# Software pipelining of the expert FFN across ScalarE, VectorE and TensorE: the gate/up products run further ahead, and the per-batch tail and prologue are reordered to match

A Trainium2 kernel in raw Bass, reviewed for correctness before it was run.

## The reference

~~~python
import numpy as np
import jax
import jax.numpy as jnp
def _softmax(x, axis=-1):
    return jax.nn.softmax(x, axis=axis)
def _gelu(x):
    return jax.nn.gelu(x, approximate=True)
def _silu(x):
    return jax.nn.silu(x)
def _sigmoid(x):
    return jax.nn.sigmoid(x)
def _layernorm(x, axis=-1, eps=1e-05):
    m = jnp.mean(x, axis=axis, keepdims=True)
    v = jnp.var(x, axis=axis, keepdims=True)
    return (x - m) / jnp.sqrt(v + eps)
def _scatter_add(tgt, idx, src, axis=0):
    return tgt.at[idx].add(src)
def _segment_sum(src, seg, n):
    return jax.ops.segment_sum(src, seg, n)
kernel_name = 'mk_flamingo_gated_d1_seqx_r8_43eec0'
def setup_inputs(seed: int=0):
    np.random.seed(seed)
    _w = jnp.asarray
    def _rec_inputs():
        import jax
        import jax.numpy as jnp
        _rk = jax.random.key(seed)
        x = 2.818e-05 + 1 * jax.random.normal(jax.random.fold_in(_rk, 1), (4, 256, 256), jnp.float32)
        _lenS = 256 - jax.random.randint(jax.random.fold_in(_rk, 7), (4,), 0, max(1, 256 // 4) + 1, jnp.int32)
        _lenS2 = 256 - jax.random.randint(jax.random.fold_in(_rk, 8), (4,), 0, max(1, 256 // 4) + 1, jnp.int32)
        _ctx_1024P = jax.random.normal(jax.random.fold_in(_rk, 11), (4, 16, 128), jnp.float32)
        _ctx_1024c = jax.random.dirichlet(jax.random.fold_in(_rk, 511), 0.3 * jnp.ones((16,), jnp.float32), (4, 256))
        _ctx_1024t = jnp.einsum('bsk,bkd->bsd', _ctx_1024c, _ctx_1024P)
        _ctx_1024t = _ctx_1024t * jax.lax.rsqrt(jnp.mean(jnp.square(_ctx_1024t)) + 1e-12) * 0.953939
        ctx_1024 = 7.22013e-05 + 1.00017 * (_ctx_1024t + 0.3 * jax.random.normal(jax.random.fold_in(_rk, 611), (4, 256, 128), jnp.float32))
        _g = jax.random.normal(jax.random.fold_in(_rk, 9001), (2, 1), jnp.float32)
        _g = jnp.sign(_g) * jnp.maximum(jnp.abs(_g), 1.0) + (_g == 0) * 1.0
        g_xattn = _g[0]
        g_ffn = _g[1]
        return (x, ctx_1024, g_xattn, g_ffn)
    x, ctx_1024, g_xattn, g_ffn = _rec_inputs()
    def _L0_xattn_setup():
        import jax, jax.numpy as jnp
        import numpy as np
        B_, L_, D_MODEL = (4, 256, 128)
        D_STATE, D_CONV, EXPAND = (16, 4, 2)
        D_INNER = EXPAND * D_MODEL
        DT_RANK = (D_MODEL + 15) // 16
        def silu(x):
            return x * jax.nn.sigmoid(x)
        key = jax.random.key(seed)
        ks = jax.random.split(key, 10)
        f32 = jnp.float32
        hidden_states = jax.random.normal(ks[0], (B_, L_, D_MODEL), dtype=f32)
        z = jax.random.normal(ks[1], (B_, D_INNER, L_), dtype=f32)
        in_proj_w = jax.random.normal(ks[2], (D_INNER, D_MODEL), dtype=f32) * 0.02
        conv_w = jax.random.normal(ks[3], (D_INNER, 1, D_CONV), dtype=f32) * 0.1
        conv_b = jax.random.normal(ks[4], (D_INNER,), dtype=f32) * 0.02
        x_proj_w = jax.random.normal(ks[5], (DT_RANK + 2 * D_STATE, D_INNER), dtype=f32) * 0.02
        dt_proj_w = jax.random.uniform(ks[6], (D_INNER, DT_RANK), dtype=f32, minval=-DT_RANK ** (-0.5), maxval=DT_RANK ** (-0.5))
        dt = jnp.exp(jax.random.uniform(ks[7], (D_INNER,), dtype=f32, minval=np.log(0.001), maxval=np.log(0.1)))
        dt_proj_b = jnp.log(jnp.expm1(dt))
        A_log = jnp.log(jnp.broadcast_to(jnp.arange(1, D_STATE + 1, dtype=f32), (D_INNER, D_STATE)))
        D = jnp.ones((D_INNER,), f32)
        return {'hidden_states': hidden_states, 'z': z, 'in_proj_w': in_proj_w, 'conv_w': conv_w, 'conv_b': conv_b, 'x_proj_w': x_proj_w, 'dt_proj_w': dt_proj_w, 'dt_proj_b': dt_proj_b, 'A_log': A_log, 'D': D}
    _L0_xattn_all = _L0_xattn_setup()
    _L0_xattn_in = {k: v for k, v in _L0_xattn_all.items() if k in ('in_proj_w', 'conv_w', 'conv_b', 'x_proj_w', 'dt_proj_w', 'dt_proj_b', 'A_log', 'D')}
    del _L0_xattn_all
    def _L0_ffn_setup():
        import jax, jax.numpy as jnp
        import numpy as np
        TOP_K = 8
        def _masked_routing(router_logits):
            T, E = router_logits.shape
            sel_w, sel_e = jax.lax.top_k(router_logits, TOP_K)
            sel_w = jax.nn.softmax(sel_w.astype(jnp.float32), axis=1)
            rows = jnp.arange(T)[:, None]
            masked = jnp.zeros((T, E), dtype=jnp.float32).at[rows, sel_e].set(sel_w)
            count = jnp.zeros((E,), dtype=jnp.int32).at[sel_e.reshape(-1)].add(1)
            return (masked, count)
        key = jax.random.key(seed)
        k1, k2, k3, k4, k5 = jax.random.split(key, 5)
        B, S, H, E, I = (1, 256, 256, 32, 96)
        return {'hidden_states': jax.random.normal(k1, (B, S, H), dtype=jnp.float32), 'gate_w': jax.random.normal(k2, (E, H), dtype=jnp.float32) * H ** (-0.5), 'w_gate_proj': jax.random.normal(k3, (E, I, H), dtype=jnp.float32) * H ** (-0.5), 'w_up_proj': jax.random.normal(k4, (E, I, H), dtype=jnp.float32) * H ** (-0.5), 'w_down_proj': jax.random.normal(k5, (E, H, I), dtype=jnp.float32) * I ** (-0.5)}
    _L0_ffn_all = _L0_ffn_setup()
    _L0_ffn_in = {k: v for k, v in _L0_ffn_all.items() if k in ('gate_w', 'w_gate_proj', 'w_up_proj', 'w_down_proj')}
    del _L0_ffn_all
    return {'x': x, 'ctx_1024': ctx_1024, 'g_xattn': g_xattn, 'g_ffn': g_ffn, 'L0_xattn_in_proj_w': _L0_xattn_in['in_proj_w'], 'L0_xattn_conv_w': _L0_xattn_in['conv_w'], 'L0_xattn_conv_b': _L0_xattn_in['conv_b'], 'L0_xattn_x_proj_w': _L0_xattn_in['x_proj_w'], 'L0_xattn_dt_proj_w': _L0_xattn_in['dt_proj_w'], 'L0_xattn_dt_proj_b': _L0_xattn_in['dt_proj_b'], 'L0_xattn_A_log': _L0_xattn_in['A_log'], 'L0_xattn_D': _L0_xattn_in['D'], 'L0_ffn_gate_w': _L0_ffn_in['gate_w'], 'L0_ffn_w_gate_proj': _L0_ffn_in['w_gate_proj'], 'L0_ffn_w_up_proj': _L0_ffn_in['w_up_proj'], 'L0_ffn_w_down_proj': _L0_ffn_in['w_down_proj']}
def reference(x, ctx_1024, g_xattn, g_ffn, L0_xattn_in_proj_w, L0_xattn_conv_w, L0_xattn_conv_b, L0_xattn_x_proj_w, L0_xattn_dt_proj_w, L0_xattn_dt_proj_b, L0_xattn_A_log, L0_xattn_D, L0_ffn_gate_w, L0_ffn_w_gate_proj, L0_ffn_w_up_proj, L0_ffn_w_down_proj):
    import jax
    import jax.numpy as jnp
    def _L0_xattn_ref(hidden_states, z, in_proj_w, conv_w, conv_b, x_proj_w, dt_proj_w, dt_proj_b, A_log, D):
        import jax, jax.numpy as jnp
        import numpy as np
        B_, L_, D_MODEL = (4, 256, 128)
        D_STATE, D_CONV, EXPAND = (16, 4, 2)
        D_INNER = EXPAND * D_MODEL
        DT_RANK = (D_MODEL + 15) // 16
        def silu(x):
            return x * jax.nn.sigmoid(x)
        Bsz, L, _ = hidden_states.shape
        d_inner, _, d_conv = conv_w.shape
        dt_rank = dt_proj_w.shape[1]
        d_state = A_log.shape[1]
        x = jnp.einsum('bld,ed->bel', hidden_states, in_proj_w)
        xc = jax.lax.conv_general_dilated(x, conv_w, window_strides=(1,), padding=[(d_conv - 1, 0)], feature_group_count=d_inner, dimension_numbers=('NCH', 'OIH', 'NCH'))
        x = silu(xc + conv_b[None, :, None])
        x_dbl = jnp.einsum('bdl,ed->bel', x, x_proj_w)
        dt_low, Bm, Cm = jnp.split(x_dbl, [dt_rank, dt_rank + d_state], axis=1)
        dt = jnp.einsum('brl,dr->bdl', dt_low, dt_proj_w)
        dt = jax.nn.softplus(dt + dt_proj_b[None, :, None])
        A = -jnp.exp(A_log)
        dt_t = jnp.moveaxis(dt, -1, 0)
        B_t = jnp.moveaxis(Bm, -1, 0)
        C_t = jnp.moveaxis(Cm, -1, 0)
        u_t = jnp.moveaxis(x, -1, 0)
        def step(state, inp):
            d, b, c, u = inp
            dA = jnp.exp(d[..., None] * A)
            state = state * dA + (d * u)[..., None] * b[:, None, :]
            y = jnp.einsum('bdn,bn->bd', state, c)
            return (state, y)
        state0 = jnp.zeros((Bsz, d_inner, d_state), x.dtype)
        _, ys = jax.lax.scan(step, state0, (dt_t, B_t, C_t, u_t))
        y = jnp.moveaxis(ys, 0, 2)
        y = y + D[None, :, None] * x
        y = y * silu(z)
        return jnp.swapaxes(y, 1, 2)
    def _L0_ffn_ref(hidden_states, gate_w, w_gate_proj, w_up_proj, w_down_proj):
        import jax, jax.numpy as jnp
        import numpy as np
        TOP_K = 8
        def _masked_routing(router_logits):
            T, E = router_logits.shape
            sel_w, sel_e = jax.lax.top_k(router_logits, TOP_K)
            sel_w = jax.nn.softmax(sel_w.astype(jnp.float32), axis=1)
            rows = jnp.arange(T)[:, None]
            masked = jnp.zeros((T, E), dtype=jnp.float32).at[rows, sel_e].set(sel_w)
            count = jnp.zeros((E,), dtype=jnp.int32).at[sel_e.reshape(-1)].add(1)
            return (masked, count)
        B, S, H = hidden_states.shape
        x = hidden_states.reshape(-1, H)
        router_logits = x @ gate_w.T
        masked_w, _count = _masked_routing(router_logits)
        g = jnp.einsum('th,eih->tei', x, w_gate_proj)
        u = jnp.einsum('th,eih->tei', x, w_up_proj)
        h = jax.nn.silu(g) * u
        h = h * masked_w[:, :, None]
        out = jnp.einsum('tei,ehi->th', h, w_down_proj)
        return out.reshape(B, S, H)
    x = x + jnp.tanh(g_xattn[0]) * _L0_xattn_ref(ctx_1024, _layernorm(x, axis=-1), L0_xattn_in_proj_w, L0_xattn_conv_w, L0_xattn_conv_b, L0_xattn_x_proj_w, L0_xattn_dt_proj_w, L0_xattn_dt_proj_b, L0_xattn_A_log, L0_xattn_D)
    x = x + jnp.tanh(g_ffn[0]) * _L0_ffn_ref(_layernorm(x, axis=-1), L0_ffn_gate_w, L0_ffn_w_gate_proj, L0_ffn_w_up_proj, L0_ffn_w_down_proj)
    return x
_drawn_inputs = setup_inputs
def setup_inputs(seed=0):
    import zlib
    import numpy as np
    out = dict(_drawn_inputs(seed))
    spreads = {'L0_xattn_D': (1.0, 0.6)}
    factors = {'ctx_1024': 4.004,
     'L0_xattn_in_proj_w': 3.955,
     'L0_xattn_conv_w': 3.94,
     'L0_xattn_conv_b': 6.547,
     'L0_xattn_x_proj_w': 8.0,
     'L0_xattn_dt_proj_w': 8.0,
     'L0_xattn_dt_proj_b': 8.0,
     'L0_xattn_A_log': 8.0,
     'L0_ffn_gate_w': 8.0,
     'L0_ffn_w_gate_proj': 8.0,
     'L0_ffn_w_up_proj': 8.0,
     'L0_ffn_w_down_proj': 8.0}
    for name, (base, spread) in spreads.items():
        noise = np.random.default_rng([zlib.crc32(name.encode()), seed]).standard_normal(out[name].shape)
        drawn = base * np.exp(spread * noise) if base else spread * noise
        out[name] = jnp.asarray(drawn.astype(out[name].dtype))
    for name, factor in factors.items():
        out[name] = (out[name] * factor).astype(out[name].dtype)
    return out
~~~

## The kernel before

This version passed the check below.

Parts that the change does not touch are left out, as marked.

~~~python
from contextlib import ExitStack
import concourse.bass as bass
from concourse import mybir
F32 = mybir.dt.float32
F16 = mybir.dt.float16
BF16 = mybir.dt.bfloat16
ALU = mybir.AluOpType
ACT = mybir.ActivationFunctionType
P = 128
B = 4
L = 256
DM = 128
H = 2
NS = 16
TAPS = 4
RANK = 8
E = 32
TOP = 8
UNITS = 96
M = E * UNITS // P
HL = H * L
PARTS = 3 * 32
LP = TAPS - 1 + L
STEPS = NS // 2
PAIRS = M // 2
CHUNKS = 8
CT = M // CHUNKS
POOL_CHUNKS = 6
EPS = 1e-5
AHEAD = 1
CREDIT = 2
YC = 1 + 2 * STEPS
ON_POOL = 2
SPLITS = 5
COLS = {}
# ... lines 36 to 40 left out
NPACK = _at
def build(nc, ctx_t, x, packed, conv_w, dt_w, sel, esel, w_gu, w_dn, out):
    with ExitStack() as stack:
        def sb(name, shape, dt=F32):
            return stack.enter_context(nc.sbuf_tensor(name, shape, dt))
        def sem(name):
            return stack.enter_context(nc.semaphore(name))
# ... lines 48 to 78 left out
        X = sb("X", [P, 2, 2, H, L])
# ... lines 80 to 112 left out
        ps = stack.enter_context(nc.psum_tensor("ps", [P, 8, 2 * L], F32))
        LG = ps[:, 0, 0:2 * E].rearrange("p (t e) -> p t e", t=2)
        Y = ps[:, 0, :]
        Bp = ps[:, 1, :].rearrange("p (k l) -> p k l", k=2)
        Cp = ps[:, 2, :].rearrange("p (k l) -> p k l", k=2)
        G, U, W = (ps[:, n, :] for n in (3, 4, 5))
        O = ps[:, 6, :]
        Oh = O.rearrange("p (i f) -> p i f", i=2)
        T = ps[:, 7, :].rearrange("p (i f) -> p i f", i=2)
        TW = ps[0:PARTS, 7, 0:L]
# ... lines 123 to 134 left out
        wd_in = sem("wd_in")
        esel_in = sem("esel_in")
        gu_hi = sem("gu_hi")
        gu_lo = sem("gu_lo")
        gu_lo_last = sem("gu_lo_last")
        consts_set = sem("consts_set")
# ... lines 141 to 217 left out
        GROUPS = ((0, 1), (1, B))
        @block.sync
        def _(sp):
# ... lines 221 to 230 left out
            for c in range(2, CHUNKS):
                sp.wait_ge(gu_lo, c - 1)
                sp.dma_start(stage[:, c % 2, :], w_gu[c]).then_inc(gu_in[c % 2], 16)
            sp.dma_start(wd[:, :, :], w_dn).then_inc(wd_in, 16)
            sp.dma_start(eselT[:, :], esel).then_inc(esel_in, 16)
            for b in range(B):
                sp.wait_ge(out_ready, b + 1 + AHEAD)
# ... lines 238 to 240 left out
        def _(pool):
# ... lines 242 to 245 left out
            def split_low(c):
                pool.wait_ge(gu_hi, c + 1)
                for i in range(CT):
                    ins = nc.gpsimd.tensor_tensor(
                        wlo[:, CT * c + i, :, :].rearrange("p w c -> p (w c)"),
                        stage[:, c % 2, i * 4 * P:(i + 1) * 4 * P],
                        whi[:, CT * c + i, :, :].rearrange("p w c -> p (w c)"), ALU.subtract)
                ins.then_inc(gu_lo, 1)
            def skip_term(b):
                pool.wait_ge(yz_ready, 1)
# ... lines 256 to 312 left out
            times_u_rest()
            with pool.Fori(1, B) as b:
                skip_term(b)
                with pool.Fori(0, STEPS - 1, 2) as s:
                    for i in range(2):
                        add_products(b, s + i, i)
                rstd(b)
        @block.scalar
        def _(act):
            act.wait_ge(packed_in, 16)
            nc.scalar.activation(tg[:, :], col("g"), ACT.Tanh).then_inc(tg_ready, 1)
            nc.scalar.activation(Aneg[:, :], col("A_log"), ACT.Exp).then_inc(A_exp, 1)
            def split_high(c):
                act.wait_ge(gu_in[c % 2], 16 * (c // 2 + 1))
                nc.scalar.activation(whi[:, CT * c:CT * c + CT, :, :].rearrange("p m w c -> p (m w c)"),
                                     stage[:, c % 2, :], ACT.Copy).then_inc(gu_hi, 1)
            def channel_tanh(b):
                act.wait_ge(ch_ready, b + 1)
                nc.scalar.activation(th[:, b, :, :], ch(b), ACT.Tanh).then_inc(th_done, 1)
            def keep_projections(b):
                act.wait_ge(low_ready, b + 1)
                if b == 0:
                    act.wait_ge(consts_set, 3)
                else:
                    act.wait_ge(dt_psum, b)
                nc.scalar.activation(dtl[0:RANK, :], plow, ACT.Copy).then_inc(low_kept, 1)
                act.wait_ge(bc_ready, b + 1)
                nc.scalar.activation(bc[:, b, :], pbc, ACT.Copy).then_inc(bc_high, 1)
            def softplus_first(n):
                b0, b1 = GROUPS[n]
                v = ch(0).unsqueeze(1) if n == 0 else ch_rest
                act.wait_ge(dt_psum, b1)
                nc.scalar.activation(ev[:, b0:b1, :, :], v, ACT.Abs).then_inc(abs_done, 1)
                nc.scalar.activation(dt[:, b0:b1, :, :], v, ACT.Relu).then_inc(relu_done, 1)
                act.wait_ge(abs_done, n + 1)
                nc.scalar.activation(ev[:, b0:b1, :, :], ev[:, b0:b1, :, :], ACT.Exp,
                                     scale=-1.0).then_inc(ev_done, 1)
                act.wait_ge(ev_done, n + 1)
                nc.scalar.activation(du[:, b0:b1, :, :], ev[:, b0:b1, :, :], ACT.Copy,
                                     bias=1.0).then_inc(one_ev, 1)
            def softplus_last(n):
                b0, b1 = GROUPS[n]
                act.wait_ge(one_ev, n + 1)
                nc.scalar.activation(th[:, b0:b1, :, :], du[:, b0:b1, :, :], ACT.Ln).then_inc(ln_done, 1)
            def decay(s, b, n0, i):
                act.wait_ge(dA_free, s + 1)
                for k in range(2):
                    for h in range(H):
                        ins = nc.scalar.activation(
                            dA[:, i, k, h, 1:], batch(dt, b)[:, h, 1:], ACT.Exp,
                            scale=Aneg[:, bass.ds(n0 + (h * NS + k), 1)])
                ins.then_inc(dA_ready, 1)
            def tanh(t):
                act.wait_ge(g_ready, t + 1)
                nc.scalar.activation(Tt, G, ACT.Tanh, scale=0.5).then_inc(tanh_done, 1)
            def keep_x2(b):
                act.wait_ge(x2_ready, 1)
                act.wait_ge(x2_ready, b + 1)
                nc.scalar.activation(batch(xs, b), x2[:, :, :], ACT.Copy).then_inc(x2_kept, 1)
            def tokens(b):
                act.wait_ge(xnT_ready, b + 1)
                nc.scalar.activation(xnT[:, :, :], T, ACT.Copy).then_inc(xnT_kept, 1)
                if not (isinstance(b, int) and b == 0):
                    act.wait_ge(up_ready, b * PAIRS)
                nc.scalar.activation(xhi[:, :, :], T, ACT.Copy).then_inc(xhi_ready, 1)
            def exponentials(b):
                act.wait_ge(nmx_ready, b + 1)
                for i in range(2):
                    ins = nc.scalar.activation(ex[:, i, :], lg[:, i, :], ACT.Exp, bias=nmx[:, i:i + 1])
                ins.then_inc(ex_ready, 1)
            channel_tanh(0)
            split_high(0)
            keep_projections(0)
            softplus_first(0)
            softplus_last(0)
            split_high(1)
            channel_tanh(1)
            act.wait_ge(dt_ready, 1)
            decay(0, 0, 0, 0)
            for s in range(STEPS):
                if s + 1 < STEPS:
                    decay(s + 1, 0, 2 * s + 2, (s + 1) % 2)
                if s == 0:
                    keep_projections(1)
                    split_high(2)
                if s == 1:
                    channel_tanh(2)
                    act.wait_ge(zh_ready, B * H)
                    act.wait_ge(rest_done, 1)
                    nc.scalar.activation(ev[:, :, :, :], sz[:, :, :, :], ACT.Tanh).then_inc(tz_done, 1)
                if s == 2:
                    channel_tanh(3)
                    keep_projections(2)
                    split_high(3)
                if s == 3:
                    split_high(4)
                    keep_projections(3)
                if s == 4:
                    act.wait_ge(sz_ready, 2)
                    softplus_first(1)
                if s == 5:
                    softplus_last(1)
                if s == 6:
                    split_high(5)
            split_high(6)
            split_high(7)
            keep_x2(0)
            tokens(0)
            exponentials(0)
            act.wait_ge(dt_ready, 2)
            with act.Fori(1, B) as b:
                with act.Fori(0, STEPS - 1, 2) as s:
                    for i in range(2):
                        tanh((b - 1) * PAIRS + s + i)
                        decay(b * STEPS + s + i, b, 2 * s + 2 * i, i)
                for p in range(STEPS, PAIRS):
                    tanh((b - 1) * PAIRS + p)
                    if p == STEPS + 1:
                        keep_x2(b)
                tokens(b)
                exponentials(b)
            with act.Fori(0, PAIRS) as p:
                tanh(p + (B - 1) * PAIRS)
        @block.vector
        def _(dve):
            for credited, n in ((silu_done, AHEAD), (glu_done, AHEAD), (h_done, AHEAD), (out_ready, AHEAD),
                                (yz_ready, AHEAD), (down_done, CREDIT), (prod_done, CREDIT), (out_sent, 16)):
                dve.sem_inc(credited, n)
            nc.vector.memset(ones[:, :], 1.0).then_inc(consts_set, 1)
            nc.vector.memset(zeros[:, :], 0.0).then_inc(consts_set, 1)
            nc.vector.memset(dtl[:, :], 1.0).then_inc(consts_set, 1)
            dve.wait_ge(packed_in, 16)
            nc.vector.tensor_scalar(hb[:, :], col("conv_b")[0:1, :], 0.5, None, ALU.mult).then_inc(w4_ready, 1)
            dve.wait_ge(cw_in, 16)
            for k in range(TAPS):
                nc.vector.scalar_tensor_tensor(w4[:, k, :], cw[:, k, :], 0.5, col("in_w"), ALU.mult,
                                               ALU.mult).then_inc(w4_ready, 1)
            dve.wait_ge(A_exp, 1)
            nc.vector.tensor_scalar(Aneg[:, :], Aneg[:, :], -1.0, None, ALU.mult).then_inc(A_ready, 1)
            dve.wait_ge(x_in, 16)
            for r in range(B * H):
                nc.vector.bn_stats(st1[:, r, :], xs[:, r // H, r % H, :]).then_inc(stats1, 1)
            dve.wait_ge(stats1, B * H)
            for r in range(B * H):
                nc.vector.bn_aggr(mv1[:, r, :], st1[:, r, :]).then_inc(mean1, 1)
            dve.wait_ge(mean1, B * H)
            nc.vector.tensor_scalar(mv1[:, :, 1], mv1[:, :, 1], EPS, None, ALU.add).then_inc(var1, 1)
            def channel_input(b):
                dve.wait_ge(th_done, b + 1)
                nc.vector.scalar_tensor_tensor(u[:, b, :, :], th[:, b, :, :], 1.0, ch(b), ALU.add,
                                               ALU.mult).then_inc(u_ready, 1)
            def half_z():
                dve.wait_ge(rstd1, 1)
                nc.vector.tensor_scalar(rs1[:, :], rs1[:, :], 0.5, None, ALU.mult).then_inc(half1, 1)
                dve.wait_ge(half1, 1)
                for r in range(B * H):
                    nc.vector.tensor_scalar(sz[:, r // H, r % H, :], xs[:, r // H, r % H, :], mv1[:, r, 0:1],
                                            rs1[:, r:r + 1], ALU.subtract, ALU.mult).then_inc(zh_ready, 1)
            def silu_z0():
                dve.wait_ge(tz_done, 1)
                dve.wait_ge(zh_ready, B * H)
                nc.vector.scalar_tensor_tensor(sz[:, 0, :, :], ev[:, 0, :, :], 1.0, sz[:, 0, :, :], ALU.add,
                                               ALU.mult).then_inc(sz_ready, 1)
            def split_rows(b):
                dve.wait_ge(bc_high, b + 1)
                nc.vector.tensor_tensor(bcr[:, :], pbc, bc[:, b, :], ALU.subtract).then_inc(bc_split, 1)
                dve.wait_ge(bc_split, 4 * b + 1)
                nc.vector.tensor_copy(bc[0:64, b, :], bcr[0:64, :]).then_inc(bc_split, 1)
                dve.wait_ge(bc_split, 4 * b + 2)
                nc.vector.tensor_tensor(bcr[0:32, :], bcr[0:32, :], bc[0:32, b, :], ALU.subtract)\
                    .then_inc(bc_split, 1)
                dve.wait_ge(bc_split, 4 * b + 3)
                nc.vector.tensor_copy(bc[0:32, b, :], bcr[0:32, :]).then_inc(bc_split, 1)
            def group(t, n):
                b0, b1 = GROUPS[n]
                return t[:, b0:b1, :, :].rearrange("p b h l -> p (b h l)")
            def rounding(n):
                dve.wait_ge(one_ev, n + 1)
                nc.vector.scalar_tensor_tensor(group(ev, n), group(du, n), -1.0, group(ev, n), ALU.add,
                                               ALU.subtract).then_inc(rest_done, 1)
            def positive0():
                dve.wait_ge(relu_done, 1)
                dve.wait_ge(rest_done, 1)
                nc.vector.tensor_tensor(group(dt, 0), group(dt, 0), group(ev, 0),
# ... lines 497 to 518 left out
            def product(b, s, i):
# ... lines 520 to 526 left out
                nc.vector.tensor_tensor(
                    Pr[:, i, :, :, :], X[:, i, :, :, :],
                    Cp.unsqueeze(2).to_broadcast([P, 2, H, L]), ALU.mult).then_inc(prod_done, 1)
            def silu(t):
                dve.wait_ge(tanh_done, t + 1)
                dve.wait_ge(glu_done, t + AHEAD)
                nc.vector.scalar_tensor_tensor(At, Tt, 1.0, G, ALU.add,
                                               ALU.mult).then_inc(silu_done, 1)
            def glu(t):
                dve.wait_ge(up_ready, t + 1)
                dve.wait_ge(h_done, t + AHEAD)
                dve.wait_ge(silu_done, t + 1 + AHEAD)
                nc.vector.scalar_tensor_tensor(Ct, U, 0.5, At, ALU.mult, ALU.mult).then_inc(glu_done, 1)
            def weigh(t, q):
                dve.wait_ge(w_ready, t + 1)
                dve.wait_ge(down_done, t + 1)
# ... lines 543 to 554 left out
            def gated_y0():
                dve.wait_ge(y_added, YC)
                nc.vector.tensor_tensor(yz[:, :, :].rearrange("p h l -> p (h l)"), Y,
                                        batch(sz, 0).rearrange("p h l -> p (h l)"), ALU.mult).then_inc(yz_ready, 1)
            def residual(b):
                dve.wait_ge(yT_ready, b + 1)
                if not (isinstance(b, int) and b == 0):
                    dve.wait_ge(x2_kept, b)
                nc.vector.scalar_tensor_tensor(x2[:, :, :], T, tg[:, 0:1], batch(xs, b), ALU.mult,
# ... lines 564 to 569 left out
            def token_variance(b):
# ... lines 571 to 576 left out
                nc.vector.tensor_scalar(mv2[:, :, 1], mv2[:, :, 1], EPS, None, ALU.add).then_inc(var_ready, 1)
            def normalise(b):
                dve.wait_ge(rstd_ready, b + 1)
                for i in range(2):
# ... lines 581 to 610 left out
                nc.vector.reciprocal(rden[:, :], den[:, :]).then_inc(rden_ready, 1)
                dve.wait_ge(rden_ready, b + 1)
                for i in range(2):
                    ins = nc.vector.tensor_scalar(w3[:, i, :, :], em[:, i:i + 1, :].to_broadcast([P, 3, E]),
                                                  rden[:, i:i + 1], None, ALU.mult)
                ins.then_inc(w3_ready, 1)
            def split_routing(b):
                dve.wait_ge(wT_ready, b + 1)
                if not (isinstance(b, int) and b == 0):
                    dve.wait_ge(w_ready, b * PAIRS)
                nc.vector.tensor_copy(ws[:, :], TW).then_inc(split_step, 1)
                dve.wait_ge(split_step, SPLITS * b + 1)
                nc.vector.tensor_tensor(wsr[:, :], TW, ws[:, :], ALU.subtract).then_inc(split_step, 1)
                dve.wait_ge(split_step, SPLITS * b + 2)
                nc.vector.tensor_copy(ws[0:64, :], wsr[0:64, :]).then_inc(split_step, 1)
                dve.wait_ge(split_step, SPLITS * b + 3)
                nc.vector.tensor_tensor(wsr[0:32, :], wsr[0:32, :], ws[0:32, :], ALU.subtract)\
                    .then_inc(split_step, 1)
                dve.wait_ge(split_step, SPLITS * b + 4)
                nc.vector.tensor_copy(ws[0:32, :], wsr[0:32, :]).then_inc(split_step, 1)
            def output(b):
                dve.wait_ge(down_done, (b + 1) * PAIRS + CREDIT)
                dve.wait_ge(x2_kept, b + 1)
                dve.wait_ge(out_sent, 16 * (b + 1))
                nc.vector.scalar_tensor_tensor(ob[:, :, :], Oh, tg[:, 1:2], batch(xs, b), ALU.mult,
                                               ALU.add).then_inc(out_ready, 1)
            channel_input(0)
            half_z()
            split_rows(0)
            rounding(0)
            positive0()
            add_log(0)
            times_u0()
            for i in range(2):
                nc.vector.memset(dA[:, i, :, :, 0:1], 0.0).then_inc(dA_free, 1)
            dve.wait_ge(du_ready, 1)
            drive(0, 0, 0)
            for s in range(STEPS):
                if s in (0, 2, 3):
                    channel_input({0: 1, 2: 2, 3: 3}[s])
                scan(s, s % 2)
                if s == 2:
                    silu_z0()
                if s in (1, 3, 4):
                    split_rows({1: 1, 3: 2, 4: 3}[s])
                if s + 1 < STEPS:
                    drive(s + 1, 0, (s + 1) % 2)
                product(0, s, s % 2)
                if s == STEPS - 3:
                    rounding(1)
                if s == STEPS - 2:
                    add_log(1)
            split_low(POOL_CHUNKS)
            gated_y0()
            residual(0)
            token_stats(0)
            token_variance(0)
            normalise(0)
            split_low(POOL_CHUNKS + 1)
            tokens_low(0)
            largest(0)
            routing(0)
            split_routing(0)
            dve.wait_ge(du_ready, 2)
            with dve.Fori(1, B) as b:
                with dve.Fori(0, STEPS - 1, 2) as s:
                    for i in range(2):
                        t = (b - 1) * PAIRS + s + i
                        silu(t)
                        drive(b * STEPS + s + i, b, i)
                        glu(t)
                        scan(b * STEPS + s + i, i)
                        weigh(t, i)
                        product(b, s + i, i)
                for p in range(STEPS, PAIRS):
                    t = (b - 1) * PAIRS + p
                    silu(t)
                    if p == STEPS + 1:
                        residual(b)
                    glu(t)
                    if p == STEPS:
                        gated_y(b)
                    if p == STEPS + 1:
                        token_stats(b)
                        token_variance(b)
                    if p == STEPS + 2:
                        normalise(b)
                    weigh(t, p % 2)
                tokens_low(b)
                largest(b)
                routing(b)
                split_routing(b)
                output(b - 1)
            with dve.Fori(0, PAIRS, 2) as p:
                for i in range(2):
                    t = p + ((B - 1) * PAIRS + i)
                    silu(t)
                    glu(t)
                    weigh(t, i)
            output(B - 1)
        @block.tensor
        def _(pe):
            mm = nc.tensor.matmul
            def channel_products(b, halves=range(H)):
                pe.wait_ge(ctx_in[b], 16)
                for h in halves:
                    mm(ch(b)[:, h, :], hb[:, h * P:(h + 1) * P], ones[:, :], start=True, stop=False)
                    for k in range(TAPS):
                        if b == 0 and h == 0:
                            pe.wait_ge(w4_ready, k + 2)
                        ins = mm(ch(b)[:, h, :], w4[:, k, h * P:(h + 1) * P], ctxp[:, b, k:k + L],
                                 start=False, stop=(k == TAPS - 1))
                if H - 1 in halves:
                    ins.then_inc(ch_ready, 1)
            def projections(b):
                pe.wait_ge(u_ready, b + 1)
                if b:
                    pe.wait_ge(low_kept, b)
                for h in range(H):
                    ins = mm(plow, col("xw_dt", h * RANK, RANK), u[:, b, h, :], start=(h == 0), stop=(h == 1))
                ins.then_inc(low_ready, 1)
                if b:
                    pe.wait_ge(bc_split, 4 * (b - 1) + 1)
                for h in range(H):
                    ins = mm(pbc, col("xw_bc", h * PARTS, PARTS), u[:, b, h, :], start=(h == 0), stop=(h == 1))
                ins.then_inc(bc_ready, 1)
            def dt_products(b):
                pe.wait_ge(low_kept, b + 1)
                for h in range(H):
                    ins = mm(ch(b)[:, h, :], dtw[:, h * P:(h + 1) * P], dtl[:, :], start=True, stop=True)
                ins.then_inc(dt_psum, 1)
            def rows_to_all(bank, b, row, ready):
                for k in range(2):
                    ins = mm(bank[:, k, :], selT[:, bass.ds(row + k, 1)].to_broadcast([PARTS, P]),
                             bc[:, bass.ds(b, 1), :].rearrange("p o l -> p (o l)"), start=True, stop=True)
                ins.then_inc(ready, 1)
            def b_rows(s, b, n0):
                if not (isinstance(s, int) and s == 0):
                    pe.wait_ge(dbu_done, s)
                rows_to_all(Bp, b, n0, b_ready)
            def c_rows(s, b, n0):
                pe.wait_ge(prod_done, s + CREDIT)
                rows_to_all(Cp, b, n0 + NS, c_ready)
            gate_part = (G, 0, silu_done, g_ready)
            up_part = (U, 1, glu_done, up_ready)
            def gate_up(t, m, parts=(gate_part, up_part)):
                for bank, w, done, ready in parts:
                    pe.wait_ge(done, t + AHEAD)
                    for i in range(2):
                        n = 0
                        for k in range(2):
                            for a, x_part in ((whi, xhi), (whi, xlo), (wlo, xhi)):
                                ins = mm(bank[:, i * L:(i + 1) * L],
                                         a[:, bass.ds(m + i, 1), 2 * w + k, :].rearrange("p o c -> p (o c)"),
                                         x_part[:, k, :], start=(n == 0), stop=(n == 5))
                                n += 1
                    ins.then_inc(ready, 1)
            def routing_rows(t, m):
                pe.wait_ge(h_done, t + AHEAD)
                for i in range(2):
                    ins = mm(W[:, i * L:(i + 1) * L], eselT[:, bass.ds((m + i) * P, P)], ws[:, :],
                             start=True, stop=True)
                ins.then_inc(w_ready, 1)
            def down(t, m, q):
                pe.wait_ge(h_done, t + 1 + AHEAD)
                for i in range(2):
                    for a in range(2):
                        ins = mm(Oh[:, a, :], Ht[:, q, i, a * P:(a + 1) * P],
                                 wd[:, bass.ds(m + i, 1), :].rearrange("p o f -> p (o f)"), start=False,
                                 stop=True, skip_group_check=True)
                ins.then_inc(down_done, 1)
            def start_y():
                pe.wait_ge(y_added, 1 + 2 * ON_POOL)
                pe.wait_ge(relu_done, 1)
                mm(Y, ident, acc[:, :, :].rearrange("p h l -> p (h l)"), start=True, stop=False)
            def add_products(s, i):
                pe.wait_ge(prod_done, s + 1 + CREDIT)
                for k in range(2):
                    mm(Y, ident, Pr[:, i, k, :, :].rearrange("p h l -> p (h l)"), start=False,
                       stop=(s == STEPS - 1 and k == 1)).then_inc(y_added, 1)
            def transpose_y(b):
                pe.wait_ge(yz_ready, b + 1 + AHEAD)
                if not (isinstance(b, int) and b == 0):
                    pe.wait_ge(split_step, SPLITS * b)
                for i in range(2):
                    for h in range(H):
                        ins = nc.tensor.transpose(T[:, i, h * P:(h + 1) * P], yz[:, h, i * P:(i + 1) * P], ident)
                ins.then_inc(yT_ready, 1)
            def transpose_tokens(b):
                pe.wait_ge(xn_ready, b + 1)
                for i in range(2):
                    for k in range(2):
                        ins = nc.tensor.transpose(T[:, k, i * P:(i + 1) * P], xn[:, i, k * P:(k + 1) * P], ident)
                ins.then_inc(xnT_ready, 1)
            def router(b):
                pe.wait_ge(xnT_kept, b + 1)
                for i in range(2):
                    for k in range(2):
                        ins = mm(LG[:, i, :], xnT[:, k, i * P:(i + 1) * P], col("gate", k * E, E),
                                 start=(k == 0), stop=(k == 1))
                ins.then_inc(lg_ready, 1)
            def transpose_routing(b):
                pe.wait_ge(w3_ready, b + 1)
                pe.wait_ge(xlo_ready, b + 1)
                for i in range(2):
                    ins = nc.tensor.transpose(TW[:, i * P:(i + 1) * P],
                                              w3[:, i, :, :].rearrange("p q e -> p (q e)"), ident)
                ins.then_inc(wT_ready, 1)
            def first_routing_rows(b):
                pe.wait_ge(split_step, SPLITS * (b + 1))
                routing_rows(b * PAIRS, 0)
            def clear_out(b):
                pe.wait_ge(out_ready, b + AHEAD)
                mm(O, zeros[:, 0:P], zeros[:, :], start=True, stop=True, skip_group_check=True)
            pe.wait_ge(packed_in, 16)
            pe.wait_ge(consts_set, 1)
            pe.wait_ge(w4_ready, 1)
            channel_products(0)
            projections(0)
            pe.wait_ge(dtw_in, 16)
            dt_products(0)
            channel_products(1)
            channel_products(2, (0,))
            pe.wait_ge(sel_in, 16)
            pe.wait_ge(bc_split, 4)
            b_rows(0, 0, 0)
            for s in range(STEPS):
                c_rows(s, 0, 2 * s)
                if s + 1 < STEPS:
                    b_rows(s + 1, 0, 2 * s + 2)
                if s == 0:
                    projections(1)
                    channel_products(2, (1,))
                if s == 1:
                    dt_products(1)
                    channel_products(3, (0,))
                if s == 2:
                    channel_products(3, (1,))
                    projections(2)
                if s == 3:
                    dt_products(2)
                    projections(3)
                if s == 4:
                    dt_products(3)
                if s == ON_POOL:
                    start_y()
                if s > ON_POOL:
                    add_products(s - 1, (s - 1) % 2)
            add_products(STEPS - 1, (STEPS - 1) % 2)
            transpose_y(0)
            transpose_tokens(0)
            pe.wait_ge(dt_ready, 2)
            router(0)
            pe.wait_ge(gu_lo, 1)
            pe.wait_ge(xlo_ready, 1)
            gate_up(0, 0)
            transpose_routing(0)
            pe.wait_ge(wd_in, 16)
            pe.wait_ge(esel_in, 16)
            clear_out(0)
            first_routing_rows(0)
            pe.wait_ge(bc_split, 4 * B)
            pe.wait_ge(gu_lo, POOL_CHUNKS)
            pe.wait_ge(gu_lo_last, CHUNKS - POOL_CHUNKS)
            with pe.Fori(1, B) as b:
                def slot(s, i, last=False):
                    t = (b - 1) * PAIRS + s
                    c_rows(b * STEPS + s, b, 2 * s)
                    gate_up(t + 1, 2 * s + 2, (gate_part,))
                    if not last:
                        b_rows(b * STEPS + s + 1, b, 2 * s + 2)
                    gate_up(t + 1, 2 * s + 2, (up_part,))
                    routing_rows(t + 1, 2 * s + 2)
                    down(t, 2 * s, i)
                b_rows(b * STEPS, b, 0)
                with pe.Fori(0, STEPS - 3, 2) as s:
                    slot(s, 0)
                    slot(s + 1, 1)
                slot(STEPS - 2, 0)
                slot(STEPS - 1, 1, last=True)
                for p in range(STEPS, PAIRS):
                    t = (b - 1) * PAIRS + p
                    if p < PAIRS - 1:
                        gate_up(t + 1, 2 * p + 2)
                        routing_rows(t + 1, 2 * p + 2)
                    if p == STEPS:
                        transpose_y(b)
                    if p == STEPS + 2:
                        transpose_tokens(b)
                    if p == PAIRS - 1:
                        router(b)
                        pe.wait_ge(xlo_ready, b + 1)
                        gate_up(b * PAIRS, 0)
                        transpose_routing(b)
                    down(t, 2 * p, p % 2)
                first_routing_rows(b)
                clear_out(b)
            with pe.Fori(0, PAIRS - 3, 2) as p:
                for i in range(2):
                    t = p + ((B - 1) * PAIRS + i)
                    m = 2 * p + 2 * i
                    gate_up(t + 1, m + 2)
                    routing_rows(t + 1, m + 2)
                    down(t, m, i)
            gate_up(B * PAIRS - 1, M - 2)
            routing_rows(B * PAIRS - 1, M - 2)
            down(B * PAIRS - 2, M - 4, 0)
            down(B * PAIRS - 1, M - 2, 1)
def kernel(**inputs):
    import numpy as np
    import ml_dtypes
    import concourse.bacc as bacc
    from concourse import mybir as mb
    from concourse.bass_utils import run_bass_kernel_spmd
    a = {k: np.asarray(v) for k, v in inputs.items()}
    def halves(v):
        return v.reshape(H, P, -1).transpose(1, 0, 2).reshape(P, -1)
    xw = a["L0_xattn_x_proj_w"]
    bc_rows = np.tile(xw[RANK:].T, (1, 3))
    packed = np.concatenate([
        a["L0_xattn_in_proj_w"].T, np.tile(a["L0_xattn_conv_b"][None, :], (P, 1)), halves(a["L0_xattn_D"][:, None]),
        halves(a["L0_xattn_A_log"]), halves(bc_rows), halves(xw[:RANK].T), halves(a["L0_ffn_gate_w"].T),
        np.tile(np.concatenate([a["g_xattn"], a["g_ffn"]])[None, :], (P, 1)),
        np.eye(P, dtype=np.float32)], axis=1)
    ctx_t = np.zeros((DM, B, LP), np.float32)
    ctx_t[:, :, TAPS - 1:] = a["ctx_1024"].transpose(2, 0, 1)
    conv_w = np.tile(a["L0_xattn_conv_w"].reshape(H * P, TAPS).T[None], (P, 1, 1))
    dt_w = np.concatenate([a["L0_xattn_dt_proj_w"].T, a["L0_xattn_dt_proj_b"][None, :]])
    sel = (np.arange(PARTS)[:, None] % 32 == np.arange(32)[None, :]).astype(ml_dtypes.bfloat16)
    esel = (np.arange(PARTS)[:, None] % 32 == np.arange(M * P)[None, :] // UNITS).astype(ml_dtypes.bfloat16)
    gu = np.stack([a["L0_ffn_w_gate_proj"], a["L0_ffn_w_up_proj"]]).reshape(2, CHUNKS, CT, P, 2, P)
    gu = gu.transpose(1, 5, 2, 0, 4, 3).reshape(CHUNKS, P, CT * 4 * P)
    dn = a["L0_ffn_w_down_proj"].transpose(0, 2, 1).reshape(M, P, L).transpose(1, 0, 2)
    arrays = {
        "ctx_t": ctx_t, "x": a["x"], "packed": packed, "conv_w": conv_w, "dt_w": dt_w,
        "sel": sel, "esel": esel, "w_gu": gu, "w_dn": dn,
    }
    arrays = {k: np.ascontiguousarray(v) for k, v in arrays.items()}
    nc = bacc.Bacc("TRN2", target_bir_lowering=False, num_devices=1)
    args = [nc.dram_tensor(k, v.shape, mb.dt.from_np(v.dtype), kind="ExternalInput").ap()
            for k, v in arrays.items()]
    args.append(nc.dram_tensor("out", (B, L, L), mb.dt.float32, kind="ExternalOutput").ap())
    build(nc, *args)
    r = run_bass_kernel_spmd(nc, [arrays], core_ids=[0])
    return r.results[0]["out"]
~~~

## The change

The change moves the expert pipeline ahead so that TensorE computes gate and up products for pair t+2 while VectorE weighs pair t and applies SiLU to pair t+1. The first pairs of each batch are primed before its loop, and the last loops are shortened to fit. The C rows of the scan are broadcast one step earlier. In the tail of each batch, the transposes, residual, normalisation and router are placed among the shifted stages so that no engine idles between batches.

~~~diff
--- before.py
+++ after.py
@@ -384,12 +384,12 @@
             split_high(0)
             keep_projections(0)
             softplus_first(0)
             softplus_last(0)
-            split_high(1)
             channel_tanh(1)
             act.wait_ge(dt_ready, 1)
             decay(0, 0, 0, 0)
+            split_high(1)
             for s in range(STEPS):
                 if s + 1 < STEPS:
                     decay(s + 1, 0, 2 * s + 2, (s + 1) % 2)
                 if s == 0:
@@ -418,21 +418,23 @@
             split_high(7)
             keep_x2(0)
             tokens(0)
             exponentials(0)
+            tanh(0)
             act.wait_ge(dt_ready, 2)
             with act.Fori(1, B) as b:
                 with act.Fori(0, STEPS - 1, 2) as s:
                     for i in range(2):
-                        tanh((b - 1) * PAIRS + s + i)
                         decay(b * STEPS + s + i, b, 2 * s + 2 * i, i)
-                for p in range(STEPS, PAIRS):
-                    tanh((b - 1) * PAIRS + p)
+                        tanh((b - 1) * PAIRS + s + i + 1)
+                for p in range(STEPS, PAIRS - 1):
+                    tanh((b - 1) * PAIRS + p + 1)
                     if p == STEPS + 1:
                         keep_x2(b)
                 tokens(b)
                 exponentials(b)
-            with act.Fori(0, PAIRS) as p:
+                tanh(b * PAIRS)
+            with act.Fori(1, PAIRS) as p:
                 tanh(p + (B - 1) * PAIRS)
         @block.vector
         def _(dve):
             for credited, n in ((silu_done, AHEAD), (glu_done, AHEAD), (h_done, AHEAD), (out_ready, AHEAD),
@@ -669,45 +671,55 @@
             split_low(POOL_CHUNKS + 1)
             tokens_low(0)
             largest(0)
             routing(0)
+            silu(0)
+            glu(0)
             split_routing(0)
             dve.wait_ge(du_ready, 2)
             with dve.Fori(1, B) as b:
                 with dve.Fori(0, STEPS - 1, 2) as s:
                     for i in range(2):
                         t = (b - 1) * PAIRS + s + i
-                        silu(t)
                         drive(b * STEPS + s + i, b, i)
-                        glu(t)
+                        weigh(t, i)
                         scan(b * STEPS + s + i, i)
-                        weigh(t, i)
+                        silu(t + 1)
                         product(b, s + i, i)
+                        glu(t + 1)
                 for p in range(STEPS, PAIRS):
                     t = (b - 1) * PAIRS + p
-                    silu(t)
-                    if p == STEPS + 1:
-                        residual(b)
-                    glu(t)
+                    weigh(t, p % 2)
+                    if p < PAIRS - 1:
+                        silu(t + 1)
                     if p == STEPS:
                         gated_y(b)
                     if p == STEPS + 1:
+                        residual(b)
+                    if p == STEPS + 2:
+                        normalise(b)
+                    if p < PAIRS - 1:
+                        glu(t + 1)
+                    if p == STEPS + 1:
                         token_stats(b)
                         token_variance(b)
-                    if p == STEPS + 2:
-                        normalise(b)
-                    weigh(t, p % 2)
                 tokens_low(b)
                 largest(b)
                 routing(b)
+                silu(b * PAIRS)
+                glu(b * PAIRS)
                 split_routing(b)
                 output(b - 1)
-            with dve.Fori(0, PAIRS, 2) as p:
+            with dve.Fori(0, PAIRS - 3, 2) as p:
                 for i in range(2):
                     t = p + ((B - 1) * PAIRS + i)
-                    silu(t)
-                    glu(t)
                     weigh(t, i)
+                    silu(t + 1)
+                    glu(t + 1)
+            weigh(B * PAIRS - 2, 0)
+            silu(B * PAIRS - 1)
+            glu(B * PAIRS - 1)
+            weigh(B * PAIRS - 1, 1)
             output(B - 1)
         @block.tensor
         def _(pe):
             mm = nc.tensor.matmul
@@ -829,12 +841,12 @@
             projections(0)
             pe.wait_ge(dtw_in, 16)
             dt_products(0)
             channel_products(1)
-            channel_products(2, (0,))
             pe.wait_ge(sel_in, 16)
             pe.wait_ge(bc_split, 4)
             b_rows(0, 0, 0)
+            channel_products(2, (0,))
             for s in range(STEPS):
                 c_rows(s, 0, 2 * s)
                 if s + 1 < STEPS:
                     b_rows(s + 1, 0, 2 * s + 2)
@@ -860,60 +872,66 @@
             transpose_y(0)
             transpose_tokens(0)
             pe.wait_ge(dt_ready, 2)
             router(0)
-            pe.wait_ge(gu_lo, 1)
+            pe.wait_ge(gu_lo, 2)
             pe.wait_ge(xlo_ready, 1)
             gate_up(0, 0)
             transpose_routing(0)
+            gate_up(1, 2)
+            pe.wait_ge(esel_in, 16)
+            first_routing_rows(0)
+            clear_out(0)
             pe.wait_ge(wd_in, 16)
-            pe.wait_ge(esel_in, 16)
-            clear_out(0)
-            first_routing_rows(0)
             pe.wait_ge(bc_split, 4 * B)
             pe.wait_ge(gu_lo, POOL_CHUNKS)
             pe.wait_ge(gu_lo_last, CHUNKS - POOL_CHUNKS)
             with pe.Fori(1, B) as b:
                 def slot(s, i, last=False):
                     t = (b - 1) * PAIRS + s
-                    c_rows(b * STEPS + s, b, 2 * s)
-                    gate_up(t + 1, 2 * s + 2, (gate_part,))
+                    routing_rows(t + 1, 2 * s + 2)
                     if not last:
                         b_rows(b * STEPS + s + 1, b, 2 * s + 2)
-                    gate_up(t + 1, 2 * s + 2, (up_part,))
-                    routing_rows(t + 1, 2 * s + 2)
                     down(t, 2 * s, i)
+                    gate_up(t + 2, 2 * s + 4, (gate_part,))
+                    if not last:
+                        c_rows(b * STEPS + s + 1, b, 2 * s + 2)
+                    gate_up(t + 2, 2 * s + 4, (up_part,))
                 b_rows(b * STEPS, b, 0)
+                c_rows(b * STEPS, b, 0)
                 with pe.Fori(0, STEPS - 3, 2) as s:
                     slot(s, 0)
                     slot(s + 1, 1)
                 slot(STEPS - 2, 0)
                 slot(STEPS - 1, 1, last=True)
                 for p in range(STEPS, PAIRS):
                     t = (b - 1) * PAIRS + p
                     if p < PAIRS - 1:
-                        gate_up(t + 1, 2 * p + 2)
                         routing_rows(t + 1, 2 * p + 2)
                     if p == STEPS:
                         transpose_y(b)
-                    if p == STEPS + 2:
+                    if p == PAIRS - 1:
+                        transpose_routing(b)
+                    down(t, 2 * p, p % 2)
+                    if p == STEPS + 1:
                         transpose_tokens(b)
-                    if p == PAIRS - 1:
+                    if p < PAIRS - 2:
+                        gate_up(t + 2, 2 * p + 4)
+                    if p == PAIRS - 2:
                         router(b)
                         pe.wait_ge(xlo_ready, b + 1)
                         gate_up(b * PAIRS, 0)
-                        transpose_routing(b)
-                    down(t, 2 * p, p % 2)
+                    if p == PAIRS - 1:
+                        gate_up(b * PAIRS + 1, 2)
                 first_routing_rows(b)
                 clear_out(b)
             with pe.Fori(0, PAIRS - 3, 2) as p:
                 for i in range(2):
                     t = p + ((B - 1) * PAIRS + i)
                     m = 2 * p + 2 * i
-                    gate_up(t + 1, m + 2)
                     routing_rows(t + 1, m + 2)
                     down(t, m, i)
-            gate_up(B * PAIRS - 1, M - 2)
+                    gate_up(t + 2, m + 4)
             routing_rows(B * PAIRS - 1, M - 2)
             down(B * PAIRS - 2, M - 4, 0)
             down(B * PAIRS - 1, M - 2, 1)
 def kernel(**inputs):
~~~

## The check

The check is the build for the chip, then a run in the instruction-level simulator with its race detector on. The run must end, and the outputs must be finite and agree with the reference within bounds. The ways it can end:

A. it passes
B. a data race: two accesses to the same memory (SBUF, PSUM or DRAM) that nothing orders, a PSUM bank conflict among them
C. a semaphore race: a wait that different increments can meet, or an increment or clear that is not ordered with a wait and can change what the wait sees
D. deadlock or hang: instructions wait on each other for ever, whether the build finds the cycle, the simulator stops, or the run times out
E. NaN or inf turns up in an output or on the way
F. wrong values: finite, but they differ from the reference by more than the check allows
G. a read of memory that was never written or still holds another tile's data, or an access out of bounds
H. the build refuses the kernel: no space, an operand or instruction that the hardware rules do not allow, or a check of the builder such as low-precision accumulation
I. the chip stops the program with an error

## The review, before the run

Constants: M = 32·96/128 = 24, PAIRS = 12, STEPS = 8, B = 4. `silu_done`, `glu_done` and `h_done` carry a credit of 1, while `down_done` and `prod_done` carry 2. `g_ready`, `up_ready`, `tanh_done` and `xn_ready` have no credit.

**Prologue.** PE runs `gate_up(0, 0)`, `transpose_routing(0)`, `gate_up(1, 2)`. The last reads m = 2 and 3, which lie in chunks 0 and 1, and `pe.wait_ge(gu_lo, 2)` covers both. Its gate part needs silu(0) and its up part needs glu(0). DVE issues both before `split_routing(0)`, and ACT issues `tanh(0)` after `exponentials(0)`. No cycle here. Moving `split_high(1)` behind `decay(0, 0, 0, 0)` only delays chunk 1. Moving `channel_products(2, (0,))` keeps PE's order within its own bank. W and O are still written after `dt_ready` reaches 2.

**Banks and buffers.**
- G: gate(t) waits for silu(t-1), and silu(t) waits for tanh(t), so ACT and DVE do not read the bank together.
- U: up(t) waits for glu(t-1).
- W: `routing_rows(t)` waits for weigh(t-1).
- At and Ct: silu(t+1) waits for glu(t), and glu(t+1) waits for weigh(t).
- Ht: weigh(t) waits for down(t-2).
- Cp: `c_rows(s+1)` waits for product(s).
- xhi: `tokens(b)` waits for `up_ready` at 12b, and the last gate_up of the old batch is p = 9, t+2 = 12b-1.
- O: `clear_out(b)` waits for output(b-1).

**Step slots.** In slot s, DVE runs drive, weigh(t), scan, silu(t+1), product, glu(t+1). PE runs routing_rows(t+1), b_rows, down(t), gate(t+2), c_rows(s+1), up(t+2). Each wait is met by an instruction earlier in the other stream. Slot 7 ends with up(9), and the slots close.

**Tail of a batch, p = 8..11.** This place deserves the least trust, because the two engines were reordered separately. Take b = 1, so t = p.

- p = 8 on DVE: weigh(8), silu(9), gated_y, glu(9). On PE: routing_rows(9), transpose_y, down(8), gate_up(10). This works.
- p = 9 on DVE: weigh(9), silu(10), residual, glu(10), token_stats, token_variance. All of it can finish.
- p = 9 on PE: routing_rows(10), down(9), then `if p == STEPS + 1: transpose_tokens(b)`, and only after that `gate_up(t + 2, 2 * p + 4)`, which is gate_up(11).
- `transpose_tokens(1)` begins with `pe.wait_ge(xn_ready, b + 1)`, which needs 2. normalise(0) supplied one increment, so normalise(1) must supply the other. The increment line is elided, but one per call is the only count consistent with that wait.
- p = 10 on DVE: weigh(10) can run. Then `silu(t + 1)` is silu(11), and `normalise(b)` stands after it.
- silu(11) needs `tanh_done` at 12. ACT has done tanh 0..10, which is 11 increments, and its next instruction is tanh(11).
- tanh(11) needs `g_ready` at 12. PE has issued gates 0..10, which is 11 increments. The twelfth is gate_up(11), behind `transpose_tokens(1)`.

The ring is closed. silu(11) waits for tanh(11), which waits for gate(11). gate(11) sits behind `transpose_tokens(1)`, which waits for normalise(1), and normalise(1) sits behind silu(11). No initial credit enters any link. The old order was sound because gate_up(11) came before `transpose_tokens` on PE and normalise came before weigh(10) on DVE.

**Last batch.** Counts agree: tanh 37..47 on ACT, silu and glu up to 47 on DVE, and gate_up up to t = 47 with m = 22 on PE. None of it is reached.

**Other failures first?** The batch-0 phase keeps its orderings, and no unordered pair appears before the stall. Shapes, dtypes and numerics are unchanged. The Trainium skill's "Debugging Trainium Hangs" page lists an unsatisfiable set of semaphore waits as a usual cause of a kernel hang, which is the pattern here.

Chances: A 3%, B 2%, C 1%, D 92%, E 0.5%, F 0.5%, G 0.5%, H 0.5%, I 0%.

Forecast: D

## The result

The version deadlocked.

~~~text
DeadlockException: Deadlock detected!
simulate(): machine quiescent with 15 timeline(s) still parked — deadlock:
  core 0 I-1831: parked on DeviceAcquire { device: Engine { engine: PE, component: WAIT_STAGE }, role: OTHER, parts: DeviceParts { mask: 65535, mode: 0 } }
  core 0 I-1831: parked on SemWait { wait: SyncWait { sync_type: semaphore, id: 164, ant_name: Some("xn_ready"), wait_mode: sem_ge_reg, wait_value: None, wait_reg: Some("PE_tmp_1828") }, receive_overhead_ns: 29 }
  core 0 I-1832: parked on DeviceAcquire { device: Engine { engine: PE, component: WAIT_STAGE }, role: OTHER, parts: DeviceParts { mask: 65535, mode: 0 } }
  core 0 I-1833: parked on DeviceAcquire { device: Engine { engine: PE, component: WAIT_STAGE }, role: OTHER, parts: DeviceParts { mask: 65535, mode: 0 } }
  core 0 I-1834: parked on DeviceAcquire { device: Engine { engine: PE, component: WAIT_STAGE }, role: OTHER, parts: DeviceParts { mask: 65535, mode: 0 } }
  core 0 I-1836: parked on DeviceAcquire { device: Engine { engine: PE, component: WAIT_STAGE }, role: OTHER, parts: DeviceParts { mask: 65535, mode: 0 } }
  core 0 I-2260: parked on SemWait { wait: SyncWait { sync_type: semaphore, id: 154, ant_name: Some("prod_done"), wait_mode: sem_ge_reg, wait_value: None, wait_reg: Some("Pool_tmp_168") }, receive_overhead_ns: 8 }
  core 0 I-464: parked on SemWait { wait: SyncWait { sync_type: semaphore, id: 181, ant_name: Some("g_ready"), wait_mode: sem_ge_reg, wait_value: None, wait_reg: Some("Activation_tmp_461") }, receive_overhead_ns: 8 }
  core 0 I-466: parked on DeviceAcquire { device: Engine { engine: Activation, component: WAIT_STAGE }, role: OTHER, parts: DeviceParts { mask: 65535, mode: 0 } }
  core 0 I-468: parked on DeviceAcquire { device: Engine { engine: Activation, component: WAIT_STAGE }, role: OTHER, parts: DeviceParts { mask: 65535, mode: 0 } }
  core 0 I-78: parked on SemWait { wait: SyncWait { sync_type: semaphore, id: 189, ant_name: Some("out_ready"), wait_mode: sem_ge_imm, wait_value: Some(2), wait_reg: None }, receive_overhead_ns: 0 }
  core 0 I-917: parked on SemWait { wait: SyncWait { sync_type: semaphore, id: 184, ant_name: Some("tanh_done"), wait_mode: sem_ge_reg, wait_value: None, wait_reg: Some("DVE_tmp_899") }, receive_overhead_ns: 11 }
  Core 0: DVE waits for ACT, ACT waits for PE, PE waits for DVE.
  The program has branches, so an instruction said to be still to come may never run.
[cut]
~~~

## The repair

A later version passed the same check. Against the failing version:

~~~diff
--- before.py
+++ after.py
@@ -683,26 +683,26 @@
                         drive(b * STEPS + s + i, b, i)
                         weigh(t, i)
                         scan(b * STEPS + s + i, i)
                         silu(t + 1)
                         product(b, s + i, i)
                         glu(t + 1)
                 for p in range(STEPS, PAIRS):
                     t = (b - 1) * PAIRS + p
                     weigh(t, p % 2)
+                    if p == STEPS + 2:
+                        normalise(b)
                     if p < PAIRS - 1:
                         silu(t + 1)
                     if p == STEPS:
                         gated_y(b)
                     if p == STEPS + 1:
                         residual(b)
-                    if p == STEPS + 2:
-                        normalise(b)
                     if p < PAIRS - 1:
                         glu(t + 1)
                     if p == STEPS + 1:
                         token_stats(b)
                         token_variance(b)
                 tokens_low(b)
                 largest(b)
                 routing(b)
                 silu(b * PAIRS)
@@ -906,23 +906,22 @@
                 for p in range(STEPS, PAIRS):
                     t = (b - 1) * PAIRS + p
                     if p < PAIRS - 1:
                         routing_rows(t + 1, 2 * p + 2)
                     if p == STEPS:
                         transpose_y(b)
                     if p == PAIRS - 1:
                         transpose_routing(b)
                     down(t, 2 * p, p % 2)
-                    if p == STEPS + 1:
-                        transpose_tokens(b)
                     if p < PAIRS - 2:
                         gate_up(t + 2, 2 * p + 4)
                     if p == PAIRS - 2:
+                        transpose_tokens(b)
                         router(b)
                         pe.wait_ge(xlo_ready, b + 1)
                         gate_up(b * PAIRS, 0)
                     if p == PAIRS - 1:
                         gate_up(b * PAIRS + 1, 2)
                 first_routing_rows(b)
                 clear_out(b)
             with pe.Fori(0, PAIRS - 3, 2) as p:
                 for i in range(2):
~~~

## Which parts matter

Each of these was run through the same check:

- only the part of the repair at lines 692 to 692 (from `if p < PAIRS - 1:`) of the failing version: failed with a data race ("PsumBankConflict: PSUM bank conflict (core 0): DVE READ(ps) and the earlier PE WRITE(ps) both use PSUM bank 7, partitions 0-31, and nothing orders them: the earlier instruction is PE instruction #897 and engine DVE is only synchronized with PE instructions through #875. Two engines may not access one 2048-byte PSUM bank within the same 32-partition quadrant at the same time, reads included and whether or not their bytes overlap (here partitions 0-127 on PE and 0-127 on DVE): the bank is one single-ported RAM per partition and the hardware does not arbitr")
- the repair without its part at lines 698 to 699 (from `if p == STEPS + 2:`) of the failing version: failed with a data race ("RaceCondition: Single-core race (core 0) / WRITE(ev) without proper synchronization with prior op WRITE(ev) which is DVE instruction #184, but this WRITE is only synchronized with DVE instructions through #182. / Prior Instruction I-917 : DVE TensorScalarPtr wait:S[rstd_ready]>=R[DVE_tmp_867] out=[dt.float32@ev_set+512:[[2048, 128], [1, 256]]] in=[dt.float32@x2_set:[[512, 128], [1, 256]], dt.float32@mv2_set:[[4, 128], [1, 1]], dt.float32@rs2_set:[[2, 128], [1, 1]]] op0=AluOpType.subtract reverse0=False op1=AluOpType.mult reverse1=False apply_transpose=Fa")
- the repair without its part at lines 915 to 916 (from `if p == STEPS + 1:`) of the failing version: failed with a data race ("PsumBankConflict: PSUM bank conflict (core 0): PE WRITE(ps) and the earlier Activation READ(ps) both use PSUM bank 7, partitions 0-31, and nothing orders them: the earlier instruction is Activation instruction #116 and engine PE is only synchronized with Activation instructions through #113. Two engines may not access one 2048-byte PSUM bank within the same 32-partition quadrant at the same time, reads included and whether or not their bytes overlap (here partitions 0-127 on Activation and 0-127 on PE): the bank is one single-ported RAM per partition and")
- only the part of the repair at lines 698 to 699 (from `if p == STEPS + 2:`) of the failing version: deadlocked, as before
- only the part of the repair at lines 915 to 916 (from `if p == STEPS + 1:`) of the failing version: deadlocked, as before
- only the part of the repair at lines 920 to 920 (from `router(b)`) of the failing version: deadlocked, as before

## Why

The fault is in how two engines' programs are ordered for p = 8..11 of a batch. The stall can be placed at b = 1. SP is parked on `out_ready` with `wait_value: Some(2)`, which is `b + 1 + AHEAD` at b = 0. `output(0)`, the last call of DVE's b = 1 trip, has therefore not run. PE waits for `xn_ready` through a register, so it is in the runtime loop and past `transpose_tokens(0)`. With PAIRS = 12, t = p at b = 1.

The code order on each engine is:

- PE at p = 9: routing_rows(10), down(9), `transpose_tokens(b)`, then `gate_up(t + 2, 2 * p + 4)`, which is gate_up(11).
- DVE at p = 10: weigh(10), silu(11), then `normalise(b)`.
- ACT: tanh(10) and `keep_x2(b)` at p = 9, then tanh(11) at p = 10.

The semaphore values follow from this.

- `xn_ready`: `transpose_tokens(1)` needs 2. normalise(0) gave one, if each call increments once (that line is elided). normalise(1) must give the other.
- `tanh_done`: silu(11) stands ahead of normalise(1) and needs 12. ACT has done tanh 0..10, which is 11.
- `g_ready`: tanh(11) needs 12. PE has issued gates 0 and 1 in the prologue, 2..9 in the eight slots and 10 at p = 8, which is 11.
- The twelfth gate, gate_up(11), stands behind `transpose_tokens(1)` on PE.

PE therefore waits for DVE, DVE for ACT and ACT for PE. The tool prints the same ring: `xn_ready` on PE, `tanh_done` on DVE, `g_ready` on ACT. SP is downstream. So is Pool's wait on `prod_done`, which in the code printed only DVE's `product` increments after the initial credit.

In the old order, gate_up(11) came before `transpose_tokens` on PE. On DVE, normalise(1) at p = 10 came before silu(11) at p = 11.

The repair is two moves, each split into an insertion and a deletion. One puts `normalise(b)` before silu(11) (line 692 inserts, 698 to 699 delete). The other puts `transpose_tokens(b)` after gate_up(11), at p = 10 ahead of `router(b)` (915 to 916 delete, 920 inserts). Both change the order and no wait value, so the cycle is gone rather than hidden. No line of the repair is unrelated.

Each of the partial runs leaves a call doubled or missing, so none of them tests a whole move by itself.

- Only 698 to 699 removes `normalise(b)`, and only 915 to 916 removes `transpose_tokens(b)`, from the runtime batches. By the code both hang for lack of a producer, and the second hang need not be this ring. Only 920 leaves the ring intact.
- Without 915 to 916, normalise is fully moved and `transpose_tokens` runs twice. An ACT read of bank 7 meets a PE write, which fits `tokens(b)` meeting the second transpose. `tokens(b)` follows tanh(11), so on that reading the ring was already open with the early transpose still in place.
- Without 698 to 699, normalise runs twice and a later `WRITE(ev)` is unordered with the one in normalise, which fits the second call.
- Only 692 also doubles normalise. With two increments per batch, `transpose_tokens(2)` could start before normalise(2), which would explain DVE's read of bank 7 meeting PE's earlier write. That is an inference.

By the code, either complete move alone opens the ring. From PE, the printed waits of weigh(10) need routing_rows(10) and down(8), both ahead of the early transpose. With the late transpose, gate_up(11) no longer waits for normalise. Neither complete move alone was run, so whether both are needed to pass is not settled.

## On a chip

A chip would hang as well: the three waits are real semaphore waits in three engines' programs, and no engine left running can meet them. This rests on the counts in the code and on the Trainium skill's "Debugging Trainium Hangs" page, which names an unsatisfiable set of semaphore waits as a cause of kernel hangs; no chip run is shown.

## The review in hindsight

The review was right, and the tool's ring of PE, ACT and DVE is the one it drew. The deciding step was to write out the trips from p = 8 to the stall for both reordered engines at b = 1 and compare counts: `tanh_done` at 11 against 12, `g_ready` at 11 against 12, and gate_up(11) "behind `transpose_tokens(1)`, which waits for normalise(1)". It also marked that the `xn_ready` increment was elided and said why one per call fits.

It has a gap that did not affect the forecast. Its list of banks leaves out bank 7, which holds both T and TW, although the change moves `transpose_tokens`, `transpose_routing` and `residual`, all of which use that bank. Two partial repairs failed on exactly that bank. The closing claim that "no unordered pair appears before the stall" was therefore not argued for bank 7, though the deadlock came first as forecast.

## What to carry to other kernels

When a pipeline is shifted by a stage on several engines, write out each engine's order for the irregular trips (prologue, tail, last batch) and follow every wait to its producer's place in the other program. A helper call, left at its old trip number (`normalise`) or moved along with the stages (`transpose_tokens`), can end up on the wrong side of a shifted stage, and two such placements can close a ring although every wait value is right. When moving a call that increments a semaphore or writes a shared PSUM bank, move it whole: a doubled call gave a race in three of the partial runs here, and a missing one gave a hang.
